# Two-layer vision state-space block with directional scans, convolution and gating

A Trainium2 kernel in raw Bass, and a series of changes to it. Each change is traced through the code, then its result is given.

For each image, layer 0 runs eight directional scans of 16 states over three channel tiles, and layer 1 runs four directions per tile. The tensor engine spreads one row of B or C at a time over all partitions into the two `WORK` banks, the scalar engine copies it to `B_all` or `C_all` and computes the decays, GpSimd forms the sources, and the vector engine scans and weighs the states. Weighted states are summed in PSUM by identity matmuls (`add_state`), while `step` slips the next scan's projections into the same `WORK` banks between spreads. Double slots by state parity and semaphore counts order all of this; `Counts.at` turns a named step into its count for image `b`.

## The inputs

The reference program's inputs, by name, type and shape:

~~~text
x: float32 [8, 32, 32, 192]
L0_conv_W_in: float32 [768, 192]
L0_conv_conv_w: float32 [384, 1, 3, 3]
L0_conv_conv_b: float32 [384]
L0_conv_x_proj_weight: float32 [8, 44, 384]
L0_conv_dt_projs_weight: float32 [8, 384, 12]
L0_conv_dt_projs_bias: float32 [8, 384]
L0_conv_A_logs: float32 [3072, 16]
L0_conv_Ds: float32 [3072]
L0_conv_ln_w: float32 [384]
L0_conv_ln_b: float32 [384]
L0_conv_W_out: float32 [192, 384]
L1_conv_W_in: float32 [192, 768]
L1_conv_conv_w: float32 [384, 1, 3, 3]
L1_conv_conv_b: float32 [384]
L1_conv_W_x: float32 [384, 44]
L1_conv_W_dt: float32 [12, 384]
L1_conv_b_dt: float32 [384]
L1_conv_A_log: float32 [384, 16]
L1_conv_D_param: float32 [384]
L1_conv_W_out: float32 [384, 192]
L1_conv_gamma: float32 [384]
L1_conv_beta: float32 [384]
~~~

## The kernel

This version passes the check below. Parts that the changes do not touch are left out, as marked.

~~~python
import concourse.bass as bass
from concourse import mybir
from contextlib import ExitStack
F32 = mybir.dt.float32
BF16 = mybir.dt.bfloat16
ALU = mybir.AluOpType
ACT = mybir.ActivationFunctionType
P = 128
NB, SIDE, C, DI, N, R, K = 8, 32, 192, 384, 16, 12, 8
T = SIDE * SIDE
HT = T // 2
CH = C // 2
J = DI // P
XR = 6 * N
PAD = SIDE + 2
PAIRS = N // 2
Q = 4
SCANS = [(0, "rows", False), (4, "rows", True), (3, "mirror", False), (7, "mirror", True),
         (1, "cols", False), (5, "cols", True), (2, "cols", True), (6, "cols", False)]
PIECES = [(0, 1), (1, 2), (2, 5), (5, 6), (6, 7), (7, 8)]
LN_1E12 = 27.631021115928547
def opens(i):
    return i == 0 or SCANS[i][1] != SCANS[i - 1][1]
def closes(i):
    return i == K - 1 or SCANS[i][1] != SCANS[i + 1][1]
def lines(ap, order):
    if order == "cols":
        v = ap.rearrange("p (r i two) -> p two i r", r=SIDE, two=2)
    else:
        v = ap.rearrange("p (i two c) -> p two i c", two=2, c=SIDE)
    if order == "mirror":
        return v[:, 0, :, ::-1], v[:, 1, :, :]
    return v[:, 0, :, :], v[:, 1, :, ::-1]
def stored(ap):
    v = ap.rearrange("p (i two c) -> p two i c", two=2, c=SIDE)
    return v[:, 0, :, :], v[:, 1, :, :]
class Counts:
    def __init__(self, known=None):
        self.known, self.now, self.marks = known, {}, {}
    def note(self, kind, step, by=1):
        self.now[kind] = self.now.get(kind, 0) + by
        self.marks[kind, step] = self.now[kind]
        return by
    def at(self, kind, step, b):
        if self.known is None:
            return 1
        return b * self.known.now[kind] + self.known.marks[kind, step]
def program(nc, counts, x, out, w_in, conv_w, conv_b, w_x0, w_dt0, dt_b0, a_log0, d0,
            w_x1, w_dt1, dt_b1, a_log1, d1, ln_w, ln_b, w_out, group_mean, eye, pick, mean_one):
    ctx = ExitStack()
    with ctx:
        def sb(name, shape, dt=F32):
            return ctx.enter_context(nc.sbuf_tensor(name, shape, dt))
        def semaphore(name):
            return ctx.enter_context(nc.semaphore(name))
# ... lines 56 to 90 left out
        def by_parity(lo):
            return room[:, lo:lo + 2 * J, :].rearrange("p (s j) t -> p s j t", s=2)
# ... lines 93 to 121 left out
        bank = ctx.enter_context(nc.psum_tensor("bank", [P, 8, HT], F32))
        WORK = (6, 7)
# ... lines 124 to 129 left out
        S = {n: semaphore("s_" + n) for n in names}
        note, at = counts.note, counts.at
        setup = semaphore("setup")
        loaded = semaphore("loaded")
        exp_a = semaphore("exp_a")
        load_x_done = semaphore("load_x_done")
        store_done = semaphore("store_done")
        decay_ready = [semaphore(f"decay_ready_tile{j}") for j in range(J)]
        source_ready = [semaphore(f"source_ready_tile{j}") for j in range(J)]
        scanned = [semaphore(f"scanned_tile{j}") for j in range(J)]
        weighted = [semaphore(f"weighted_tile{j}") for j in range(J)]
        summed = [semaphore(f"summed_tile{j}") for j in range(J)]
        B_spread = semaphore("B_spread")
        C_spread = semaphore("C_spread")
        B_ready = semaphore("B_ready")
        C_ready = semaphore("C_ready")
        taps_ready = semaphore("taps_ready")
        win0_loaded = semaphore("win0_loaded")
        a1_ready = semaphore("a1_ready")
        decay1_ready = semaphore("decay1_ready")
        gate1_ready = semaphore("gate1_ready")
        src1_ready = semaphore("src1_ready")
        pool1_ready = semaphore("pool1_ready")
        dve1_ready = semaphore("dve1_ready")
        scanned1 = semaphore("scanned1")
        hsum_ready = semaphore("hsum_ready")
        weighted1 = semaphore("weighted1")
        summed1 = semaphore("summed1")
        NB_SPREAD = K * N + J * N
        def halves(h):
            return slice(h * HT, (h + 1) * HT)
        block = ctx.enter_context(nc.Block())
        LOADS = 16
        @block.sync
        def _(sp):
            def load(dst, src):
                sp.dma_start(dst, src).then_inc(loaded, 16)
# ... lines 167 to 182 left out
            def load_x(b):
                src = x[slice(b, b + 1) if isinstance(b, int) else bass.ds(b, 1), :, :]
                sp.dma_start(xT[:, :, :], src.rearrange("o (h p) t -> p (o h) t", p=CH)).then_inc(load_x_done, 16)
            def load_win(l, sem, by=16):
                sp.dma_start(win, w_in[l, :, 0:DI].rearrange("(h p) m -> p h m", p=CH)).then_inc(sem, by)
            def load_wz(l):
                kind = f"load_wz{l}"
                sp.dma_start(w_z[l], w_in[l, :, DI:2 * DI].rearrange("(h p) m -> p h m", p=CH)).then_inc(
                    S[kind], note(kind, 0, 16))
            def load_wout(l):
                kind = f"load_wout{l}"
                sp.dma_start(wout[l], w_out[l].rearrange("(j p) c -> p j c", p=P)).then_inc(S[kind], note(kind, 0, 16))
            def image(b, more):
                for i, (k, _, _) in enumerate(SCANS):
                    if i >= 2:
                        sp.wait_ge(S["ev"], at("ev", ("dt", 0, i - 2, J - 1, 1), b))
                    slot = f"load_wx{i % 2}"
                    sp.dma_start(wx[:, i % 2, :, :], w_x0[k]).then_inc(S[slot], note(slot, i, 16))
# ... lines 201 to 203 left out
                load_wout(0)
                sp.wait_ge(S["yev"], at("yev", (0, K - 1, J - 1), b))
                load_win(1, S["load_win1"], note("load_win1", 0, 16))
                load_wz(1)
                load_wout(1)
                sp.wait_ge(S["yev"], at("yev", (1, J - 1), b))
                if more:
                    load_win(0, win0_loaded)
# ... lines 212 to 225 left out
        def _(pe):
            last = {}
            def work(b, h, step, waits, products, rows=P, cols=HT):
                free = last[h](b) if last[h] else None
                ev_waits = [w for w in waits if w[0] == "ev"]
                if free and not (ev_waits and free[0] is S["ev"]):
                    pe.wait_ge(*free)
                for kind, s in waits:
                    pe.wait_ge(S[kind], at(kind, s, b))
                for i, (lhsT, rhs) in enumerate(products):
                    ins = nc.tensor.matmul(bank[0:rows, WORK[h], 0:cols], lhsT, rhs,
                                           start=(i == 0), stop=(i == len(products) - 1))
                ins.then_inc(S["mm"], note("mm", step))
                last[h] = lambda b, step=step: (S["ev"], at("ev", step, b))
            def front(b, l):
# ... lines 241 to 245 left out
                    pe.wait_ge(S["load_win1"], at("load_win1", 0, b))
                for m in range(J):
                    for h in range(2):
                        work(b, h, ("in", l, m, h), [("xn", (l, 1))],
                             [(win[:, c, m * P:(m + 1) * P], xn[:, c, halves(h)]) for c in range(2)])
                pe.wait_ge(taps_ready, b * 2 + (l + 1))
                pe.wait_ge(S["pad"], at("pad", l, b))
                for h in range(2):
                    r0 = h * (SIDE // 2)
                    work(b, h, ("conv", l, h), [("ev", ("in", l, J - 1, 1))],
                         [(taps[:, t, :],
                           padded[:, J - 1, r0 + t // 3:r0 + t // 3 + SIDE // 2, t % 3:t % 3 + SIDE])
                          for t in range(9)])
            def gate_projection(b, l, j):
                if j == 0:
                    pe.wait_ge(S[f"load_wz{l}"], at(f"load_wz{l}", 0, b))
                for h in range(2):
                    work(b, h, ("z", l, j, h), [("xz", (l, 1))],
                         [(w_z[l][:, c, j * P:(j + 1) * P], xz[l][:, c, halves(h)]) for c in range(2)])
            def prepare_bc(b, l, i):
                if l == 1:
                    for h in range(2):
                        work(b, h, ("xd", 1, 0, h), [("u", (1, J - 2)), ("ev", ("conv", 1, 1))],
                             [(wx1[:, j, :], u[:, j, halves(h)]) for j in range(J)], rows=XR + R)
                    return
                if i == 0:
                    pe.wait_ge(S["u"], at("u", (0, J - 2), b))
                    pe.wait_ge(S["ev"], at("ev", ("conv", 0, 1), b))
                pe.wait_ge(S[f"load_wx{i % 2}"], at(f"load_wx{i % 2}", i, b))
                eighth = SIDE // 4
                for h in range(2):
                    pe.wait_ge(*last[h](b))
                    dst = stored(bank[0:XR + R, WORK[h], :])
                    for line in range(2):
                        for j in range(J):
                            rhs = lines(u[:, j, :], SCANS[i][1])[line][:, h * eighth:(h + 1) * eighth, :]
                            ins = nc.tensor.matmul(dst[line], wx[:, i % 2, j, :], rhs,
                                                   start=(j == 0), stop=(j == J - 1))
                    ins.then_inc(S["mm"], note("mm", ("xd", 0, i, h)))
                    last[h] = lambda b, step=("xd", 0, i, h): (S["ev"], at("ev", step, b))
            def prepare_dt(b, l, i, j):
                w = wdt[XR:XR + R, i % 2, :] if l == 0 else wdt1[XR:XR + R, :]
                for h in range(2):
                    work(b, h, ("dt", l, i, j, h), [("ev", ("xd", l, i, h))] if l == 0 and i > 0 and j == 0 else [],
                         [(w[:, j * P:(j + 1) * P], xdbl[XR:XR + R, halves(h)])])
            def spread(row, par, sem):
                for h in range(2):
                    ins = nc.tensor.matmul(bank[:, WORK[h], :], pick_row[:, row].broadcast_to([XR, P]),
                                           parts[:, par, halves(h)], start=True, stop=True)
                ins.then_inc(sem, 1)
            def add_state(b, G, j, p, start, stop):
                for h in range(2):
                    ins = nc.tensor.matmul(yacc0[:, j, h, :], identity[:, :], state0[:, p, j, halves(h)],
                                           start=start, stop=stop)
                ins.then_inc(summed[j], 1)
            def step(b, i, n):
                if n not in (1, 2, 10, 12) or (i == K - 1 and n == 1):
                    return None
                done = b * NB_SPREAD + (i * N + n + 2)
                for h in range(2):
                    last[h] = lambda b, v=done: (C_ready, v)
                if i == K - 1:
                    j = (2, 10, 12).index(n)
                    gate_projection(b, 0, j)
                    return "z", 0, j, 1
                if n == 1:
                    prepare_bc(b, 0, i + 1)
                    return "xd", 0, i + 1, 1
                j = (2, 10, 12).index(n)
                prepare_dt(b, 0, i + 1, j)
                return "dt", 0, i + 1, j, 1
            def pair0(b, i, it, prepared=None):
                for p in range(2):
                    n = it * 2 + p
                    static = isinstance(n, int)
                    G = b * (K * N) + i * N + it * 2 + p
                    GS = b * NB_SPREAD + i * N + it * 2 + p
                    ahead = [(2, 0, C_ready, GS + 1, B_spread),
                             (1, N, B_ready, GS + 3, C_spread)]
                    for lead, row0, sem, value, signal in ahead:
                        par, row = i % 2, n + lead
                        if static and row >= N:
                            if i == K - 1:
                                continue
                            par, row = (i + 1) % 2, row - N
                            if n == N - 2:
                                pe.wait_ge(S["parts"], at("parts", (0, i + 1), b))
                        if lead == 2 and prepared:
                            pe.wait_ge(S["ev"], at("ev", prepared, b))
                        if static and i == K - 1 and n == N - 2 and lead == 1:
                            pe.wait_ge(C_ready, GS + 1)
                        else:
                            pe.wait_ge(sem, value)
                        row = row + row0
                        spread(slice(row, row + 1) if static else bass.ds(row, 1), par, signal)
                    if p == 1 or static:
                        prepared = None
                    if static:
                        prepared = step(b, i, n)
                    start, stop = static and n == 0 and opens(i), static and n == N - 1 and closes(i)
                    for j in range(J):
                        if start and i > 0:
                            pe.wait_ge(S["yev"], at("yev", (0, i - 1, j), b))
                        pe.wait_ge(weighted[j], G + 1)
                        add_state(b, G, j, p, start, stop)
                return prepared
            def scans0(b):
                prepare_bc(b, 0, 0)
                for j in range(J):
                    prepare_dt(b, 0, 0, j)
                pe.wait_ge(S["parts"], at("parts", (0, 0), b))
                GS = b * NB_SPREAD
                pe.wait_ge(*last[1](b))
                spread(slice(0, 1), 0, B_spread)
                pe.wait_ge(B_ready, GS + 1)
                spread(slice(1, 2), 0, B_spread)
                pe.wait_ge(B_ready, GS + 2)
                spread(slice(N, N + 1), 0, C_spread)
                for i in range(K):
                    prepared = None
                    for lo, hi in PIECES:
                        if hi - lo == 1:
                            prepared = pair0(b, i, lo, prepared)
                        else:
                            with pe.Fori(lo, hi) as it:
                                pair0(b, i, it)
            def pair1(b, j, it, first, end):
                for p in range(2):
                    n = it * 2 + p
                    G = b * (J * N) + j * N + it * 2 + p
                    GS = b * NB_SPREAD + (K * N + j * N) + it * 2 + p
                    is0 = first and p == 0
                    is15 = end and p == 1
                    if not is15:
                        sel = slice(n + 1, n + 2) if isinstance(n, int) else bass.ds(n + 1, 1)
                        if is0:
                            pe.wait_ge(B_ready, GS + 1)
                        else:
                            pe.wait_ge(C_ready, GS)
                        spread(sel, 0, B_spread)
                    selC = slice(n + N, n + N + 1) if isinstance(n, int) else bass.ds(n + N, 1)
                    if not is15:
                        pe.wait_ge(B_ready, GS + 2)
                    else:
                        pe.wait_ge(C_ready, GS)
                    spread(selC, 0, C_spread)
                    if not (first and j == 0):
                        pe.wait_ge(weighted1, G - 1)
                    def add_direction(q):
                        pe.wait_ge(scanned1, G * 4 + (q + 1))
                        for h in range(2):
                            if q < 2:
                                rhs = state1[:, p, q, halves(h)]
                            else:
                                rhs = state1[:, p, q, :].rearrange("p (c r) -> p r c", c=SIDE)[
                                    :, h * (SIDE // 2):(h + 1) * (SIDE // 2), :]
                            ins = nc.tensor.matmul(hsum[:, p, h, :], identity[:, :], rhs,
                                                   start=(q == 0), stop=(q == Q - 1))
                        ins.then_inc(hsum_ready, 1)
# ... lines 405 to 410 left out
            def add_weighted(b, j, G, slot, start, stop):
                if start and j > 0:
                    pe.wait_ge(S["yev"], at("yev", (1, j - 1), b))
                pe.wait_ge(weighted1, G)
                for h in range(2):
                    ins = nc.tensor.matmul(yacc1[:, h, :], identity[:, :], yc1[:, slot, halves(h)],
                                           start=start, stop=stop)
                ins.then_inc(summed1, 1)
            def scans1(b):
                prepare_bc(b, 1, 0)
                for j in range(J):
                    prepare_dt(b, 1, 0, j)
                pe.wait_ge(S["parts"], at("parts", (1, 0), b))
                for j in range(J):
                    if j == 0:
                        pe.wait_ge(*last[1](b))
                    else:
                        pe.wait_ge(C_ready, b * NB_SPREAD + (K * N + j * N))
                    spread(slice(0, 1), 0, B_spread)
                    pair1(b, j, 0, True, False)
# ... lines 431 to 468 left out
        def _(act):
            def take(b, step, dst, h, func=ACT.Copy, rows=P, cols=HT, src=None, **kw):
                act.wait_ge(S["mm"], at("mm", step, b))
                nc.scalar.activation(dst, bank[0:rows, WORK[h], 0:cols] if src is None else src, func,
                                     **kw).then_inc(S["ev"], note("ev", step))
            def front(b, l):
# ... lines 475 to 489 left out
                for j in range(J - 1):
                    act.wait_ge(S["conv"], at("conv", (l, j, 8), b))
                    nc.scalar.activation(u[:, j, :], u[:, j, :], ACT.Silu).then_inc(S["u"], note("u", (l, j)))
                for j in range(J):
                    if j < J - 1:
                        act.wait_ge(S["u"], at("u", (l, j), b))
                    else:
                        act.wait_ge(S["ev"], at("ev", ("conv", l, 1), b))
                    nc.scalar.activation(y[:, j, :], u[:, j, :], ACT.Copy, scale=skip[:, l, j:j + 1]).then_inc(
                        S["yinit"], note("yinit", (l, j)))
            def prepare_bc(b, l, i):
                for h in range(2):
                    take(b, ("xd", l, i, h), xdbl[:, halves(h)], h, rows=XR + R)
                slot = parts[:, i % 2, :]
                act.wait_ge(S["ev"], at("ev", ("xd", l, i, 1), b))
                nc.scalar.activation(slot[:, :], xdbl[0:XR, :], ACT.Copy).then_inc(S["p1"], note("p1", (l, i)))
            def second_part(b, l, i):
                slot = parts[:, i % 2, :]
                act.wait_ge(S["r1"], at("r1", (l, i), b))
                nc.scalar.activation(slot[32:64, :], xdbl[32:64, :], ACT.Copy).then_inc(S["p2"], note("p2", (l, i, 0)))
                nc.scalar.activation(slot[64:96, :], xdbl[64:96, :], ACT.Copy).then_inc(S["p2"], note("p2", (l, i)))
            def take_dt(b, l, i, j):
                delta = delta0[:, i % 2, j, :] if l == 0 else delta1[:, j, :]
                bias = dtb0[:, SCANS[i][0], j:j + 1] if l == 0 else dtb1[:, j:j + 1]
                for h in range(2):
                    take(b, ("dt", l, i, j, h), delta[:, halves(h)], h, func=ACT.Identity, bias=bias)
            def absolute(b, l, i, j):
                delta = delta0[:, i % 2, j, :] if l == 0 else delta1[:, j, :]
                e = du0[:, i % 2, j, :] if l == 0 else du1[:, j, :]
                act.wait_ge(S["ev"], at("ev", ("dt", l, i, j, 1), b))
                nc.scalar.activation(e, delta, ACT.Abs).then_inc(S["ab"], note("ab", (l, i, j)))
            def exponent(b, l, i, j):
                e = du0[:, i % 2, j, :] if l == 0 else du1[:, j, :]
                act.wait_ge(S["ab"], at("ab", (l, i, j), b))
                nc.scalar.activation(e, e, ACT.Exp, scale=-1.0).then_inc(S["ex"], note("ex", (l, i, j)))
            def logarithms(b, l, i):
                for j in range(J):
                    e = du0[:, i % 2, j, :] if l == 0 else du1[:, j, :]
                    act.wait_ge(S["ex"], at("ex", (l, i, j), b))
                    if j == 0 and i > 0:
                        act.wait_ge(S["dl"], at("dl", (l, i - 1, J - 1), b))
                    nc.scalar.activation(soft[l][:, j, :], e, ACT.Ln, bias=1.0).then_inc(
                        S["ln"], note("ln", (l, i, j)))
            def prepare_first(b, l):
                prepare_bc(b, l, 0)
                second_part(b, l, 0)
                for j in range(J):
                    take_dt(b, l, 0, j)
                for j in range(J):
                    absolute(b, l, 0, j)
                for j in range(J):
                    exponent(b, l, 0, j)
                logarithms(b, l, 0)
            def take_spread(GS, slot, sem_in, sem_out, dst):
                act.wait_ge(sem_in, GS + 1)
                nc.scalar.activation(dst[:, slot, :], bank[:, WORK[0]:WORK[1] + 1, :].rearrange("p h t -> p (h t)"),
                                     ACT.Copy).then_inc(sem_out, 1)
            def step(b, i, n):
                if i == K - 1:
                    if n in (2, 10, 12):
                        j = (2, 10, 12).index(n)
                        for h in range(2):
                            take(b, ("z", 0, j, h), gate[0][:, j, halves(h)], h)
                    if n == N - 1:
                        act.wait_ge(S["ev"], at("ev", ("z", 0, J - 1, 1), b))
                        for j in range(J):
                            nc.scalar.activation(gate[0][:, j, :], gate[0][:, j, :], ACT.Silu).then_inc(
                                S["silu"], note("silu", (0, j)))
                    return
                i = i + 1
                if n == 1:
                    prepare_bc(b, 0, i)
                if n == 2:
                    take_dt(b, 0, i, 0)
                    absolute(b, 0, i, 0)
                if n == 3:
                    exponent(b, 0, i, 0)
                    second_part(b, 0, i)
                if n == 10:
                    take_dt(b, 0, i, 1)
                    absolute(b, 0, i, 1)
                if n == 11:
                    exponent(b, 0, i, 1)
                if n == 12:
                    take_dt(b, 0, i, 2)
                    absolute(b, 0, i, 2)
                if n == 13:
                    exponent(b, 0, i, 2)
                    logarithms(b, 0, i)
            def decays(b, i, n, it, p, fresh, G):
                for j in range(J):
                    if isinstance(n, int) and n == 0:
                        act.wait_ge(S["dl"], at("dl", (0, i, j), b))
                    if not fresh:
                        act.wait_ge(scanned[j], G - 1)
                    col = (SCANS[i][0] * J + j) * N + n
                    sel = slice(col, col + 1) if isinstance(col, int) else bass.ds(col, 1)
                    nc.scalar.activation(decay0[:, p, j, :], delta0[:, i % 2, j, :], ACT.Exp,
                                         scale=a0[:, sel]).then_inc(decay_ready[j], 1)
            def pair0(b, i, it):
                for p in range(2):
                    n = it * 2 + p
                    static = isinstance(n, int)
                    G = b * (K * N) + i * N + it * 2 + p
                    GS = b * NB_SPREAD + i * N + it * 2 + p
                    final = static and i == K - 1
                    if not (final and n == N - 1):
                        if static and n == N - 1:
                            decays(b, i + 1, 0, 0, 0, False, G + 1)
                        else:
                            decays(b, i, n + 1, it, 1 - p, static and i == 0 and n == 0, G + 1)
                    if not (final and n >= N - 2):
                        act.wait_ge(source_ready[J - 1], G + 1)
                        take_spread(GS + 2, p, B_spread, B_ready, B_all)
                    if not (final and n == N - 1):
                        if not (static and i == 0 and n == 0):
                            act.wait_ge(weighted[J - 1], G)
                        take_spread(GS + 1, 1 - p, C_spread, C_ready, C_all)
                    if static:
                        step(b, i, n)
            def scans0(b):
                prepare_first(b, 0)
                GS = b * NB_SPREAD
                decays(b, 0, 0, 0, 0, True, 0)
                take_spread(GS, 0, B_spread, B_ready, B_all)
                take_spread(GS + 1, 1, B_spread, B_ready, B_all)
                take_spread(GS, 0, C_spread, C_ready, C_all)
                for i in range(K):
                    for lo, hi in PIECES:
                        if hi - lo == 1:
                            pair0(b, i, lo)
                        else:
                            with act.Fori(lo, hi) as it:
                                pair0(b, i, it)
            def pair1(b, j, it, first, end):
                for p in range(2):
                    n = it * 2 + p
                    G = b * (J * N) + j * N + it * 2 + p
                    GS = b * NB_SPREAD + (K * N + j * N) + it * 2 + p
# ... lines 629 to 660 left out
            def scans1(b):
                prepare_first(b, 1)
                for j in range(J):
                    GS = b * NB_SPREAD + (K * N + j * N)
                    if j > 0:
                        act.wait_ge(src1_ready, b * (J * N) + j * N - 1)
                    take_spread(GS, 0, B_spread, B_ready, B_all)
                    pair1(b, j, 0, True, False)
                    with act.Fori(1, PAIRS - 1) as it:
                        pair1(b, j, it, False, False)
                    pair1(b, j, PAIRS - 1, False, True)
            def take_gate(b, j):
                for h in range(2):
                    take(b, ("z", 1, j, h), gate[1][:, j, halves(h)], h, func=ACT.Silu)
            def tail(b, l):
# ... lines 676 to 687 left out
                for h in range(2):
                    act.wait_ge(S["ev"], at("ev", ("var", l, h), b))
                    nc.scalar.activation(rs[:, halves(h)], rs[:, halves(h)], ACT.Exp, scale=-0.5).then_inc(
                        S["rs"], note("rs", (l, h)))
# ... lines 692 to 710 left out
        def _(pool):
            def prepare_dt(b, l, i, j):
                delta = delta0[:, i % 2, j, :] if l == 0 else delta1[:, j, :]
                du = du0[:, i % 2, j, :] if l == 0 else du1[:, j, :]
                pool.wait_ge(S["dl"], at("dl", (l, i, j), b))
                if l == 1:
                    nc.gpsimd.tensor_tensor(du, delta, u[:, j, :], ALU.mult).then_inc(S["du"], note("du", (1, 0, j)))
                    return
                for d, dt, src in zip(stored(du), stored(delta), lines(u[:, j, :], SCANS[i][1])):
                    nc.gpsimd.tensor_tensor(d, dt, src, ALU.mult).then_inc(S["du"], note("du", (0, i, j)))
            def pair0(b, i, it, first, end):
                for p in range(2):
                    G = b * (K * N) + i * N + it * 2 + p
                    GS = b * NB_SPREAD + i * N + it * 2 + p
                    for j in range(J):
                        if first and p == 0:
                            pool.wait_ge(S["du"], at("du", (0, i, j), b))
                        if not (i == 0 and first):
                            pool.wait_ge(scanned[j], G - 1)
                        if j == 0:
                            pool.wait_ge(B_ready, GS + 1)
                        nc.gpsimd.tensor_tensor(source0[:, p, j, :], du0[:, i % 2, j, :], B_all[:, p, :],
                                                ALU.mult).then_inc(source_ready[j], 1)
            def scans0(b):
                for j in range(J):
                    prepare_dt(b, 0, 0, j)
                for i in range(K):
                    for lo, hi in PIECES:
                        if hi - lo == 1:
                            pair0(b, i, lo, lo == 0, hi == PAIRS)
                        else:
                            with pool.Fori(lo, hi) as it:
                                pair0(b, i, it, False, False)
                    if i < K - 1:
                        for j in range(J):
                            prepare_dt(b, 0, i + 1, j)
            def pair1(b, j, it, first, end):
                for p in range(2):
                    G = b * (J * N) + j * N + it * 2 + p
                    GS = b * NB_SPREAD + (K * N + j * N) + it * 2 + p
# ... lines 751 to 766 left out
            def scans1(b):
                for j in range(J):
                    prepare_dt(b, 1, 0, j)
                for j in range(J):
                    pair1(b, j, 0, True, False)
                    with pool.Fori(1, PAIRS - 1) as it:
                        pair1(b, j, it, False, False)
                    pair1(b, j, PAIRS - 1, False, True)
            def make_taps(l):
                nc.gpsimd.tensor_tensor(
                    taps[:, :, :], identity[:, :].unsqueeze(1).broadcast_to([P, 9, P]),
                    cw[:, l, J - 1, :].unsqueeze(2).broadcast_to([P, 9, P]), ALU.mult).then_inc(taps_ready, 1)
# ... lines 779 to 788 left out
        def _(dve):
            def front(b, l):
# ... lines 791 to 805 left out
                dve.wait_ge(S["stat"], at("stat", (l, "m2"), b))
                nc.vector.tensor_tensor(mv[:, :, 1], mv[:, :, 1], sq2[:, :], ALU.add).then_inc(
                    S["stat"], note("stat", (l, "msq")))
                dve.wait_ge(S["ev"], at("ev", ("gn", l), b))
                dve.wait_ge(S["stat"], at("stat", (l, "msq"), b))
                nc.vector.tensor_tensor(sq2[:, :], gs[:, :, 0], gs[:, :, 0], ALU.mult).then_inc(
# ... lines 812 to 822 left out
                for tap in range(9):
                    dr, dc = tap // 3, tap % 3
                    for j in range(J - 1):
                        dst = u[:, j, :].rearrange("p (r c) -> p r c", c=SIDE)
                        src = padded[:, j, dr:dr + SIDE, dc:dc + SIDE]
                        if tap == 0:
                            dve.wait_ge(S["pad"], at("pad", l, b))
                            dve.wait_ge(S["ev"], at("ev", ("in", l, j, 1), b))
                            ins = nc.vector.tensor_scalar(dst, src, cw[:, l, j, 0:1], cb[:, l, j:j + 1],
                                                          ALU.mult, ALU.add)
                        else:
                            dve.wait_ge(S["conv"], at("conv", (l, j, tap - 1), b))
                            ins = nc.vector.scalar_tensor_tensor(dst, src, cw[:, l, j, tap:tap + 1], dst,
                                                                 ALU.mult, ALU.add)
                        ins.then_inc(S["conv"], note("conv", (l, j, tap)))
            def first_rest(b, l, i):
                slot = parts[:, i % 2, :]
                dve.wait_ge(S["p1"], at("p1", (l, i), b))
                nc.vector.tensor_tensor(xdbl[0:XR, :], xdbl[0:XR, :], slot[:, :], ALU.subtract).then_inc(
                    S["r1"], note("r1", (l, i)))
            def third_part(b, l, i):
                slot = parts[:, i % 2, :]
                dve.wait_ge(S["p2"], at("p2", (l, i), b))
                dve.wait_ge(S["r1"], at("r1", (l, i), b))
                nc.vector.tensor_tensor(slot[64:96, :], xdbl[64:96, :], slot[64:96, :], ALU.subtract).then_inc(
                    S["parts"], note("parts", (l, i)))
            def prepare_dt(b, l, i, j):
                delta = delta0[:, i % 2, j, :] if l == 0 else delta1[:, j, :]
                e = du0[:, i % 2, j, :] if l == 0 else du1[:, j, :]
                log_w, d = soft[l][:, j, :], soft[l][:, J, :]
                if j > 0 or i > 0:
                    dve.wait_ge(S["g1"], at("g1", (l, i, j - 1) if j > 0 else (l, i - 1, J - 1), b))
                dve.wait_ge(S["ln"], at("ln", (l, i, j), b))
                nc.vector.tensor_scalar(d, e, 1.0, 1.0, ALU.add, ALU.subtract).then_inc(S["d"], note("d", (l, i, j)))
                dve.wait_ge(S["d"], at("d", (l, i, j), b))
                nc.vector.tensor_tensor(e, e, d, ALU.subtract).then_inc(S["g1"], note("g1", (l, i, j)))
                dve.wait_ge(S["g1"], at("g1", (l, i, j), b))
                nc.vector.tensor_tensor(e, e, log_w, ALU.add).then_inc(S["g"], note("g", (l, i, j)))
                dve.wait_ge(S["g"], at("g", (l, i, j), b))
                nc.vector.scalar_tensor_tensor(delta, delta, 0.0, e, ALU.max, ALU.add).then_inc(
                    S["dl"], note("dl", (l, i, j)))
            def norm_again(b, l):
                for c in range(2):
                    nc.vector.tensor_scalar(xz[l][:, c, :], xT[:, c, :], gs[:, c, 0:1], rstd[:, c:c + 1],
                                            ALU.subtract, ALU.mult).then_inc(S["xz"], note("xz", (l, c)))
            def step(b, i, n):
                if i == K - 1:
                    if n == 0:
                        norm_again(b, 0)
                    return
                if n == 2:
                    first_rest(b, 0, i + 1)
                if n == 10:
                    third_part(b, 0, i + 1)
                if n == 14:
                    prepare_dt(b, 0, i + 1, 0)
                if n == 15:
                    prepare_dt(b, 0, i + 1, 1)
                    prepare_dt(b, 0, i + 1, 2)
            def pair0(b, i, it, first):
                back = SCANS[i][2]
                for p in range(2):
                    G = b * (K * N) + i * N + it * 2 + p
                    GS = b * NB_SPREAD + i * N + it * 2 + p
                    def run(ap):
                        return ap[:, ::-1] if back else ap
                    def scan(j):
                        dve.wait_ge(decay_ready[j], G + 1)
                        dve.wait_ge(source_ready[j], G + 1)
                        if not (i == 0 and first):
                            dve.wait_ge(summed[j], G - 1)
                        nc.vector.tensor_tensor_scan(run(state0[:, p, j, :]), run(decay0[:, p, j, :]),
                                                     run(source0[:, p, j, :]), 0.0, ALU.mult, ALU.add).then_inc(scanned[j], 1)
                    def weigh(j):
                        dve.wait_ge(scanned[j], G + 1)
                        if j == 0:
                            dve.wait_ge(C_ready, GS + 1)
                        state = state0[:, p, j, :]
                        nc.vector.tensor_tensor(state, state, C_all[:, p, :], ALU.mult).then_inc(weighted[j], 1)
                    scan(0)
                    scan(1)
                    weigh(0)
                    scan(2)
                    weigh(1)
                    weigh(2)
                    if first and p == 0 and i > 0 and closes(i - 1):
                        collect0(b, i - 1)
                    if isinstance(it, int):
                        step(b, i, it * 2 + p)
            def collect0(b, i):
                for j in range(J):
                    dve.wait_ge(summed[j], b * (K * N) + (i + 1) * N)
                    if i < 2:
                        dve.wait_ge(S["yinit"], at("yinit", (0, j), b))
                    else:
                        before = max(q for q in range(i) if closes(q))
                        dve.wait_ge(S["yev"], at("yev", (0, before, j), b))
                    acc = yacc0[:, j, :, :].rearrange("p h t -> p (h t)")
                    for dst, src in zip(lines(y[:, j, :], SCANS[i][1]), stored(acc)):
                        nc.vector.tensor_tensor(dst, dst, src, ALU.add).then_inc(S["yev"], note("yev", (0, i, j)))
            def scans0(b):
                first_rest(b, 0, 0)
                third_part(b, 0, 0)
                for j in range(J):
                    prepare_dt(b, 0, 0, j)
                for i in range(K):
                    for lo, hi in PIECES:
                        if hi - lo == 1:
                            pair0(b, i, lo, lo == 0)
                        else:
                            with dve.Fori(lo, hi) as it:
                                pair0(b, i, it, False)
                collect0(b, K - 1)
            def weigh1(b, j, G, GS, slot, start):
                dve.wait_ge(hsum_ready, G * 4)
                dve.wait_ge(C_ready, GS)
                if not start:
                    dve.wait_ge(summed1, G - 1)
                nc.vector.tensor_tensor(yc1[:, slot, :], hsum[:, slot, :, :].rearrange("p h t -> p (h t)"),
                                        C_all[:, slot, :], ALU.mult).then_inc(weighted1, 1)
            def pair1(b, j, it, first, end):
                for p in range(2):
                    G = b * (J * N) + j * N + it * 2 + p
                    GS = b * NB_SPREAD + (K * N + j * N) + it * 2 + p
                    def scan(q):
                        dve.wait_ge(decay1_ready, G * 2 + (1 + q // 2))
                        state, decay = state1[:, p, q, :], decay1[:, p, q // 2, :]
                        if q % 2:
                            state, decay = state[:, ::-1], decay[:, ::-1]
                        nc.vector.tensor_tensor_scan(state, decay, state, 0.0, ALU.mult, ALU.add).then_inc(scanned1, 1)
# ... lines 953 to 981 left out
            def scans1(b):
# ... lines 983 to 987 left out
                for j in range(J):
# ... lines 989 to 996 left out
                    G = b * (J * N) + (j + 1) * N
# ... lines 998 to 1039 left out
def kernel(**inputs):
# ... lines 1041 to 1045 left out
    def channels(a):
        return np.moveaxis(a.reshape(J, P, *a.shape[1:]), 0, 1)
    def three(w):
        return channels(np.concatenate([w[:, R:]] * 3 + [w[:, :R]], axis=1))
# ... lines 1050 to 1053 left out
    arrays = {
# ... lines 1055 to 1073 left out
        "pick": np.tile(np.eye(2 * N, dtype=np.float32), (3, 1)),
# ... lines 1075 to 1077 left out
    def build(counts):
        nc = bacc.Bacc("TRN2", target_bir_lowering=False, num_devices=1)
        ins = {k: nc.dram_tensor("in_" + k, a.shape, mybir.dt.from_np(a.dtype), kind="ExternalInput").ap()
               for k, a in arrays.items()}
        out = nc.dram_tensor("out_x", arrays["x"].shape, F32, kind="ExternalOutput").ap()
        program(nc, counts, out=out, **ins)
        return nc
# ... lines 1085 to 1091 left out
~~~

## The check

Each version is built for the chip and then run in the instruction-level simulator with its race detector on. The run must end, and the outputs must be finite and agree with the reference within bounds. A version can fail by a data race (a PSUM bank conflict among them), a semaphore race, a deadlock, NaN or inf, wrong values, a read of memory that it has not written, or a refusal by the build. The simulator fills memory that was never written with NaN and refuses most reads of bytes that still belong to an earlier tile.

## Change 1, to the kernel above

~~~diff
--- before.py
+++ after.py
@@ -301,9 +301,9 @@
             def step(b, i, n):
                 if n not in (1, 2, 10, 12) or (i == K - 1 and n == 1):
                     return None
-                done = b * NB_SPREAD + (i * N + n + 2)
-                for h in range(2):
-                    last[h] = lambda b, v=done: (C_ready, v)
+                done = b * NB_SPREAD + (i * N + n + 3)
+                for h in range(2):
+                    last[h] = lambda b, v=done: (B_ready, v)
                 if i == K - 1:
                     j = (2, 10, 12).index(n)
                     gate_projection(b, 0, j)
@@ -320,34 +320,36 @@
                     static = isinstance(n, int)
                     G = b * (K * N) + i * N + it * 2 + p
                     GS = b * NB_SPREAD + i * N + it * 2 + p
-                    ahead = [(2, 0, C_ready, GS + 1, B_spread),
-                             (1, N, B_ready, GS + 3, C_spread)]
-                    for lead, row0, sem, value, signal in ahead:
+                    def spread_ahead(lead, row0, signal):
                         par, row = i % 2, n + lead
                         if static and row >= N:
-                            if i == K - 1:
-                                continue
                             par, row = (i + 1) % 2, row - N
-                            if n == N - 2:
-                                pe.wait_ge(S["parts"], at("parts", (0, i + 1), b))
-                        if lead == 2 and prepared:
-                            pe.wait_ge(S["ev"], at("ev", prepared, b))
-                        if static and i == K - 1 and n == N - 2 and lead == 1:
-                            pe.wait_ge(C_ready, GS + 1)
-                        else:
-                            pe.wait_ge(sem, value)
                         row = row + row0
                         spread(slice(row, row + 1) if static else bass.ds(row, 1), par, signal)
+                    def add(j):
+                        start, stop = static and n == 0 and opens(i), static and n == N - 1 and closes(i)
+                        if start and i > 0:
+                            pe.wait_ge(S["yev"], at("yev", (0, i - 1, j), b))
+                        pe.wait_ge(weighted[j], G + 1)
+                        add_state(b, G, j, p, start, stop)
+                    final = static and i == K - 1
+                    if not (final and n == N - 1):
+                        if prepared:
+                            pe.wait_ge(S["ev"], at("ev", prepared, b))
+                        pe.wait_ge(B_ready, GS + 2)
+                        spread_ahead(1, N, C_spread)
+                    add(0)
+                    if not (final and n >= N - 2):
+                        if static and n == N - 2:
+                            pe.wait_ge(S["parts"], at("parts", (0, i + 1), b))
+                        pe.wait_ge(C_ready, GS + 2)
+                        spread_ahead(2, 0, B_spread)
+                    add(1)
                     if p == 1 or static:
                         prepared = None
                     if static:
                         prepared = step(b, i, n)
-                    start, stop = static and n == 0 and opens(i), static and n == N - 1 and closes(i)
-                    for j in range(J):
-                        if start and i > 0:
-                            pe.wait_ge(S["yev"], at("yev", (0, i - 1, j), b))
-                        pe.wait_ge(weighted[j], G + 1)
-                        add_state(b, G, j, p, start, stop)
+                    add(2)
                 return prepared
             def scans0(b):
                 prepare_bc(b, 0, 0)
@@ -358,9 +360,9 @@
                 pe.wait_ge(*last[1](b))
                 spread(slice(0, 1), 0, B_spread)
                 pe.wait_ge(B_ready, GS + 1)
+                spread(slice(N, N + 1), 0, C_spread)
+                pe.wait_ge(C_ready, GS + 1)
                 spread(slice(1, 2), 0, B_spread)
-                pe.wait_ge(B_ready, GS + 2)
-                spread(slice(N, N + 1), 0, C_spread)
                 for i in range(K):
                     prepared = None
                     for lo, hi in PIECES:
@@ -598,13 +600,13 @@
                             decays(b, i + 1, 0, 0, 0, False, G + 1)
                         else:
                             decays(b, i, n + 1, it, 1 - p, static and i == 0 and n == 0, G + 1)
-                    if not (final and n >= N - 2):
-                        act.wait_ge(source_ready[J - 1], G + 1)
-                        take_spread(GS + 2, p, B_spread, B_ready, B_all)
                     if not (final and n == N - 1):
                         if not (static and i == 0 and n == 0):
                             act.wait_ge(weighted[J - 1], G)
                         take_spread(GS + 1, 1 - p, C_spread, C_ready, C_all)
+                    if not (final and n >= N - 2):
+                        act.wait_ge(source_ready[J - 1], G + 1)
+                        take_spread(GS + 2, p, B_spread, B_ready, B_all)
                     if static:
                         step(b, i, n)
             def scans0(b):
@@ -612,8 +614,8 @@
                 GS = b * NB_SPREAD
                 decays(b, 0, 0, 0, 0, True, 0)
                 take_spread(GS, 0, B_spread, B_ready, B_all)
+                take_spread(GS, 0, C_spread, C_ready, C_all)
                 take_spread(GS + 1, 1, B_spread, B_ready, B_all)
-                take_spread(GS, 0, C_spread, C_ready, C_all)
                 for i in range(K):
                     for lo, hi in PIECES:
                         if hi - lo == 1:
~~~

The change alternates C and B spreads, C first, puts the `add_state` calls between them in the tensor engine's `pair0`, and reorders the `take_spread` calls to match. Two things are to be checked: whether every write to the `WORK` banks, those after `step` included, waits on the `B_ready` or `C_ready` count of the preceding take, and whether `add(0)` ahead of the B spread leaves no cycle of waits.

`scans0` now spreads B0, C0, B1, and state n spreads C(n+1), then B(n+2). C(n+1) waits for `B_ready` at `GS + 2`, the count after the take of B(n+1). B(n+2) waits for `C_ready` at `GS + 2`, the count after the take of C(n+1). One `take_spread` reads both `WORK` banks, so one count frees both. `step` follows B(n+2) and names `B_ready` at `i * N + n + 3`, that spread's take; the next C spread also waits for `ev` at `prepared`. Every write follows the preceding read.

`add(0)` of state n waits for `weighted[0]` at `G + 1`. That multiply comes after `scan(0)` and `scan(1)`, which need B(n), the decays of state n and `summed` of state n - 2, and it needs C(n) itself. The scalar engine writes those decays and takes C(n) in its state n - 1, and both spreads were issued before state n. Nothing there needs B(n+2). The scalar engine takes C, then B, then runs `step`, the order in which the tensor engine fills the banks, so no circle closes.

Verdict: it passes the check.

Result: the version passed the check.

## Change 2, to the kernel above

~~~diff
--- before.py
+++ after.py
@@ -274,7 +274,9 @@
                 pe.wait_ge(S[f"load_wx{i % 2}"], at(f"load_wx{i % 2}", i, b))
                 eighth = SIDE // 4
                 for h in range(2):
-                    pe.wait_ge(*last[h](b))
+                    free = last[h](b)
+                    if free[0] is not S["ev"]:
+                        pe.wait_ge(*free)
                     dst = stored(bank[0:XR + R, WORK[h], :])
                     for line in range(2):
                         for j in range(J):
~~~

The change makes the layer-0 `prepare_bc` on the tensor engine skip the wait from `last[h]` when that wait is on `S["ev"]`. Two things are to be checked: whether at `i == 0` the wait on `("conv", 0, 1)` covers the count that `last[h]` names for both halves, and whether at every later `i` `last[h]` holds a `C_ready` wait that is still issued.

At `i == 0` the function has already waited for `S["ev"]` at `("conv", 0, 1)`. The last `work` calls in `front` are the two convolution halves, so `last[h]` names `("conv", 0, h)`. For `h = 1` that is the same count. For `h = 0` it is an earlier one, an order the kernel already uses in layer 1, where `work` drops the wait from `last[0]` because `("ev", ("conv", 1, 1))` is listed. Each `take` adds one on completion, and the Trainium skill's PSUM page gives ScalarE a strict FIFO queue, so the later count includes the read of bank 6.

Every later call is `prepare_bc(b, 0, i + 1)` from `step` at `n == 1`. Just before it, `step` sets both `last[h]` to `(C_ready, v)` with `v` equal to `b * NB_SPREAD + i * N + 3`. `free[0]` is then `C_ready`, so the new branch issues the wait. The `h = 0` pass replaces only `last[0]`. The preceding spread is C of state 2, and its take, the third of the scan, brings `C_ready` to `v` after reading both banks.

Verdict: it passes the check.

Result: the version passed the check.

## Change 3, on top of change 1

~~~diff
--- before.py
+++ after.py
@@ -17,7 +17,7 @@
 Q = 4
 SCANS = [(0, "rows", False), (4, "rows", True), (3, "mirror", False), (7, "mirror", True),
          (1, "cols", False), (5, "cols", True), (2, "cols", True), (6, "cols", False)]
-PIECES = [(0, 1), (1, 2), (2, 5), (5, 6), (6, 7), (7, 8)]
+PIECES = [(0, 1), (1, 4), (4, 5), (5, 6), (6, 7), (7, 8)]
 LN_1E12 = 27.631021115928547
 def opens(i):
     return i == 0 or SCANS[i][1] != SCANS[i - 1][1]
@@ -299,19 +299,19 @@
                                            start=start, stop=stop)
                 ins.then_inc(summed[j], 1)
             def step(b, i, n):
-                if n not in (1, 2, 10, 12) or (i == K - 1 and n == 1):
+                if n not in (0, 8, 9, 10) or (i == K - 1 and n == 0):
                     return None
                 done = b * NB_SPREAD + (i * N + n + 3)
                 for h in range(2):
                     last[h] = lambda b, v=done: (B_ready, v)
                 if i == K - 1:
-                    j = (2, 10, 12).index(n)
+                    j = n - 8
                     gate_projection(b, 0, j)
                     return "z", 0, j, 1
-                if n == 1:
+                if n == 0:
                     prepare_bc(b, 0, i + 1)
                     return "xd", 0, i + 1, 1
-                j = (2, 10, 12).index(n)
+                j = n - 8
                 prepare_dt(b, 0, i + 1, j)
                 return "dt", 0, i + 1, j, 1
             def pair0(b, i, it, prepared=None):
@@ -548,8 +548,8 @@
                                      ACT.Copy).then_inc(sem_out, 1)
             def step(b, i, n):
                 if i == K - 1:
-                    if n in (2, 10, 12):
-                        j = (2, 10, 12).index(n)
+                    if n in (9, 10, 11):
+                        j = n - 9
                         for h in range(2):
                             take(b, ("z", 0, j, h), gate[0][:, j, halves(h)], h)
                     if n == N - 1:
@@ -561,23 +561,14 @@
                 i = i + 1
                 if n == 1:
                     prepare_bc(b, 0, i)
-                if n == 2:
-                    take_dt(b, 0, i, 0)
-                    absolute(b, 0, i, 0)
-                if n == 3:
-                    exponent(b, 0, i, 0)
+                if n == 8:
                     second_part(b, 0, i)
-                if n == 10:
-                    take_dt(b, 0, i, 1)
-                    absolute(b, 0, i, 1)
-                if n == 11:
-                    exponent(b, 0, i, 1)
-                if n == 12:
-                    take_dt(b, 0, i, 2)
-                    absolute(b, 0, i, 2)
-                if n == 13:
-                    exponent(b, 0, i, 2)
-                    logarithms(b, 0, i)
+                if n in (9, 10, 11):
+                    take_dt(b, 0, i, n - 9)
+                if n in (10, 11, 12):
+                    exponent(b, 0, i, n - 10)
+                if n in (9, 10, 11):
+                    absolute(b, 0, i, n - 9)
             def decays(b, i, n, it, p, fresh, G):
                 for j in range(J):
                     if isinstance(n, int) and n == 0:
@@ -595,11 +586,15 @@
                     G = b * (K * N) + i * N + it * 2 + p
                     GS = b * NB_SPREAD + i * N + it * 2 + p
                     final = static and i == K - 1
+                    if final and n == N - 1:
+                        step(b, i, n)
                     if not (final and n == N - 1):
                         if static and n == N - 1:
                             decays(b, i + 1, 0, 0, 0, False, G + 1)
                         else:
                             decays(b, i, n + 1, it, 1 - p, static and i == 0 and n == 0, G + 1)
+                    if static and not (final and n == N - 1):
+                        step(b, i, n)
                     if not (final and n == N - 1):
                         if not (static and i == 0 and n == 0):
                             act.wait_ge(weighted[J - 1], G)
@@ -607,8 +602,8 @@
                     if not (final and n >= N - 2):
                         act.wait_ge(source_ready[J - 1], G + 1)
                         take_spread(GS + 2, p, B_spread, B_ready, B_all)
-                    if static:
-                        step(b, i, n)
+                    if static and n == 12 and i < K - 1:
+                        logarithms(b, 0, i + 1)
             def scans0(b):
                 prepare_first(b, 0)
                 GS = b * NB_SPREAD
@@ -872,13 +867,13 @@
                     if n == 0:
                         norm_again(b, 0)
                     return
-                if n == 2:
+                if n == 1:
                     first_rest(b, 0, i + 1)
-                if n == 10:
+                if n == 9:
                     third_part(b, 0, i + 1)
+                if n == 13:
+                    prepare_dt(b, 0, i + 1, 0)
                 if n == 14:
-                    prepare_dt(b, 0, i + 1, 0)
-                if n == 15:
                     prepare_dt(b, 0, i + 1, 1)
                     prepare_dt(b, 0, i + 1, 2)
             def pair0(b, i, it, first):
~~~

The change moves the next scan's preparation to other state indices, shifts the looped piece in `PIECES`, and calls the scalar engine's `step` right after `decays`. Two things are to be checked: whether each `WORK` result of the tensor engine's `step` is taken before the next C spread without a cycle of waits, and whether `second_part`, `third_part`, `logarithms` and `prepare_dt` finish before `parts` and `dl` are needed.

The tensor engine's `step` runs at n = 0, 8, 9, 10, after B(n+2), and waits for that spread's take through `B_ready` at `n + 3` within the scan. State n + 1 is static each time, so `prepared` reaches it and C(n+2) waits for the result's `ev`. The scalar engine takes the results one state later, in its `step` at states 1, 9, 10, 11, after the take of B(n+2) and before that of C(n+2): the same order. Its wait on `S["mm"]` lies behind `add(1)` of state n, which needs decays and C(n) from its own state n - 1. No circle closes.

`first_rest` in state 1 gives `r1`, `second_part` in state 8 gives `p2`, and `third_part` in state 9 gives `parts`, which the tensor engine awaits at n = 14. The exponents run in states 10 to 12 and `logarithms` ends state 12. The vector engine runs `prepare_dt` in states 13 and 14, needing from the scalar engine nothing past state 13. The next scan's `dl` is awaited by its `decays`, issued in state 15, and by GpSimd's `prepare_dt` after the source of state 15, so it arrives.

Verdict: it passes the check.

Result: the version passed the check.
